# A change to a kernel

A Trainium2 kernel in Tile for eight cores. Each change is traced through the code before it is run; then its result is given, and at the end why.

## The inputs

From the reference program:

~~~python
kernel_name = 'mk_xattn_seq_d2_seqx_r2_c9be3d'
~~~

The reference program's inputs, by name, type and shape, before any split over the cores:

~~~text
x: bfloat16 [8, 100, 512]
ctx_1024: bfloat16 [8, 722, 512]
L0_xattn_wq: bfloat16 [512, 512]
L0_xattn_bq: bfloat16 [512]
L0_xattn_wk: bfloat16 [512, 512]
L0_xattn_bk: bfloat16 [512]
L0_xattn_wv: bfloat16 [512, 512]
L0_xattn_bv: bfloat16 [512]
L0_xattn_wo: bfloat16 [512, 512]
L0_xattn_bo: bfloat16 [512]
L0_xattn_ln1_g: bfloat16 [512]
L0_xattn_ln1_b: bfloat16 [512]
L0_xattn_ln2_g: bfloat16 [512]
L0_xattn_ln2_b: bfloat16 [512]
L0_xattn_w1: bfloat16 [512, 2048]
L0_xattn_b1: bfloat16 [2048]
L0_xattn_w2: bfloat16 [2048, 512]
L0_xattn_b2: bfloat16 [512]
L1_xattn_Wq: bfloat16 [512, 1024]
L1_xattn_Wk: bfloat16 [512, 1024]
L1_xattn_Wv: bfloat16 [512, 1024]
L1_xattn_Wfc: bfloat16 [1024, 512]
L1_xattn_gamma: bfloat16 [512]
L1_xattn_beta: bfloat16 [512]
~~~

## The kernel

This version passes the check below.

~~~python
from concourse import mybir
from concourse.libnrt import PhysicalAddress, get_dma_mask_from_physical, logical_to_physical_core_id
BF = mybir.dt.bfloat16
F32 = mybir.dt.float32
ACT = mybir.ActivationFunctionType
OP = mybir.AluOpType
AX = mybir.AxisListType
ENG = mybir.EngineType
SQ, SK, E = 100, 722, 512
SKP = 768
KT = 6
KN = [128] * 5 + [82]
TABLE = "natural_log_exp_and_others"
def input_shard_spec():
    b = ("core_a", "core_b", "hbm")
    return {"x": (b, None, None), "ctx_1024": (b, None, None)}
def kernel(tc, ins, outs):
    nc = tc.nc
    from contextlib import ExitStack
    from itertools import chain
    with ExitStack() as es:
        cst = es.enter_context(tc.sbuf_pool(name="cst", bufs=1))
        wk_ = es.enter_context(tc.sbuf_pool(name="work", bufs=3))
        pools = {}
        def psum(wide, narrow):
            if pools:
                pools["stack"].close()
            st = pools["stack"] = es.enter_context(ExitStack())
            pools["p1"] = st.enter_context(tc.psum_pool(name=f"p{wide}{len(names)}", bufs=wide, reuse_waits="tile"))
            pools["s"] = st.enter_context(tc.psum_pool(name=f"s{wide}{len(names)}", bufs=narrow, reuse_waits="tile"))
            names.append(wide)
        names = []
        es.enter_context(tc.manual_schedule(engines={ENG.PE, ENG.Activation, ENG.DVE, ENG.SP}))
        psum(2, 4)
        def T(shape, dt, name):
            return cst.tile(shape, dt, name=name)
        def P1T():
            return pools["p1"].tile([128, 2, 512], F32, name="p1")
        def S(shape=(128, 512), dt=F32):
            return pools["s"].tile(list(shape), dt, name="s")
        craw = T([128, KT, E], BF, "craw")
        xs = T([128, E], BF, "xs")
        ctx = ins["ctx_1024"]
        nc.sync.dma_start(out=craw[:, 0, :], in_=ctx[0, 0:128, :])
        nc.scalar.dma_start(out=craw[:, 1, :], in_=ctx[0, 128:256, :])
        nc.scalar.dma_start(out=craw[:, 2, :], in_=ctx[0, 256:384, :])
        nc.scalar.dma_start(out=craw[:, 3:5, :], in_=ctx[0, 384:640, :].rearrange("(t p) d -> p t d", p=128))
        def wtile(key, kt, n):
            return T([128, kt, n], BF, "w_" + key), ins[key][:, :].rearrange("(k p) n -> p k n", p=128)
        wk, wk_d = wtile("L0_xattn_wk", 4, 512)
        wq, wq_d = wtile("L0_xattn_wq", 4, 512)
        wv, wv_d = wtile("L0_xattn_wv", 4, 512)
        wo, wo_d = wtile("L0_xattn_wo", 4, 512)
        w1, w1_d = wtile("L0_xattn_w1", 4, 2048)
        w2, w2_d = wtile("L0_xattn_w2", 16, 512)
        Wk = [T([128, 4, 512], BF, f"Wk{i}") for i in range(2)]
        Wk_d = ins["L1_xattn_Wk"][:, :].rearrange("(k p) n -> p k n", p=128)
        Wq, Wq_d = wtile("L1_xattn_Wq", 4, 1024)
        Wv, Wv_d = wtile("L1_xattn_Wv", 4, 1024)
        Wf, Wf_d = wtile("L1_xattn_Wfc", 8, 512)
        for i in range(2):
            nc.sync.dma_start(out=Wv[:, 2 * i : 2 * i + 2, 0:512], in_=Wv_d[:, 2 * i : 2 * i + 2, 0:512])
        nc.sync.dma_start(out=craw[:82, 5, :], in_=ctx[0, 640:722, :])
        nc.sync.dma_start(out=xs[:SQ, :], in_=ins["x"][0, :, :])
        nc.sync.dma_start(out=Wk[0][:], in_=Wk_d[:, :, 0:512])
        nc.sync.dma_start(out=wk[:], in_=wk_d)
        prmA = T([8, 128], BF, "prmA")
        prmC = T([12, 128], BF, "prmC")
        prmB = T([24, 128], BF, "prmB")
        for i, nme in enumerate(["ln1_g", "ln1_b"]):
            nc.scalar.dma_start(out=prmA[4 * i : 4 * i + 4, :], in_=ins["L0_xattn_" + nme][:].rearrange("(a b) -> a b", b=128))
        nc.scalar.preload_act_table_set(TABLE)
        ident = T([128, 128], BF, "ident")
        nc.gpsimd.memset(ident[:], 0.0)
        nc.gpsimd.affine_select(
            out=ident[:], in_=ident[:], compare_op=OP.not_equal, fill=1.0, base=0, pattern=[[-1, 128]], channel_multiplier=1
        )
        ones = T([1, 128], BF, "ones")
        nc.gpsimd.memset(ones[:], 1.0)
        eps_t = {}
        for e in (1e-5, 1e-6):
            t = T([128, 1], F32, "eps%d" % len(eps_t))
            nc.gpsimd.memset(t[:], e)
            eps_t[e] = t
        mv = T([128, KT + 1, 2], F32, "mv")
        nc.gpsimd.memset(mv[:], 1.0)
        cn = T([128, KT, E], BF, "cn")
        nc.gpsimd.memset(cn[64:128, 5, :], 0.0)
        for i, nme in enumerate(["bk", "bq", "bv"]):
            nc.gpsimd.dma_start(out=prmC[4 * i : 4 * i + 4, :], in_=ins["L0_xattn_" + nme][:].rearrange("(a b) -> a b", b=128))
        def bload(key):
            t = T([128, E], BF, "b_" + key)
            nc.gpsimd.dma_start(out=t[:], in_=ins[key][:].partition_broadcast(128))
            return t
        for i, (nme, r0, nr) in enumerate([("ln2_g", 0, 4), ("ln2_b", 4, 4), ("b1", 8, 16)]):
            nc.gpsimd.dma_start(out=prmB[r0 : r0 + nr, :], in_=ins["L0_xattn_" + nme][:].rearrange("(a b) -> a b", b=128))
        K0T = T([128, 4, SKP], BF, "K0T")
        QP = 112
        Q0T = T([128, 4, QP], BF, "Q0T")
        V0 = T([128, KT, 16, 33], BF, "V0")
        K1T = T([128, 8, SKP], BF, "K1T")
        V1 = T([128, KT, 16, 65], BF, "V1")
        Q1T = T([128, 8, QP], BF, "Q1T")
        nc.gpsimd.memset(Q0T[:, :, SQ:QP], 0.0)
        nc.gpsimd.memset(Q1T[:, :, SQ:QP], 0.0)
        nc.gpsimd.memset(K1T[:, :, SK:SKP], 0.0)
        nc.gpsimd.memset(V0[:, :, :, 32:33], 1.0)
        nc.gpsimd.memset(V1[:, :, :, 64:65], 1.0)
        sel1 = T([128, 128], BF, "sel1")
        nc.gpsimd.memset(sel1[:], 0.0)
        for r in range(2):
            nc.gpsimd.memset(sel1[64 * r : 64 * r + 1, :], 1.0)
        NM = 4
        ms = []
        for i in range(NM):
            m = T([128, 128], BF, f"m{i}")
            nc.gpsimd.memset(m[:], 0.0)
            ms.append(m)
        NP = 4
        pTs = []
        for i in range(NP):
            p = T([128, 2, KT, 128], BF, f"pT{i}")
            nc.gpsimd.memset(p[:, :, :, SQ:128], 0.0)
            pTs.append(p)
        xps = []
        for i in range(3):
            t = T([QP, 2, SKP], BF, f"xp{i}")
            nc.gpsimd.memset(t[:, :, SK:SKP], 0.0)
            xps.append(t)
        def rstd_of(out, var, eps):
            nc.scalar.activation(out, var, ACT.Ln, bias=eps_t[eps][: var.shape[0], :])
            nc.scalar.activation(out, out, ACT.Exp, scale=-0.5)
        PARTS = [(0, 256), (256, 256)]
        every = [T([128, 8, w], BF, f"every{c0}") for c0, w in PARTS]
        for t in every:
            nc.gpsimd.memset(t[:SQ], 0.0)
        rows = T([1, 2, E], BF, "rows")
        nc.gpsimd.dma_start(out=rows[:, 0, :], in_=ins["L0_xattn_bo"][:].unsqueeze(0))
        b2B = bload("L0_xattn_b2")
        gaB = bload("L1_xattn_gamma")
        beB = bload("L1_xattn_beta")
        st = T([128, KT + 1, 6], F32, "st")
        rs = T([128, KT + 1, 1], F32, "rs")
        xn = T([128, E], BF, "xn")
        cT = T([128, 4, SK], BF, "cT")
        nT = craw[:].rearrange("p t e -> p (t e)").rearrange("p (d k) -> p d k", d=4)
        cnT = T([128, KT, 4, 128], BF, "cnT")
        def ln_stats(i, src, n):
            nc.vector.bn_stats(st[:n, i, :], src)
            nc.vector.bn_aggr(mv[:n, i, :], st[:n, i, :])
        def ln_apply(i, dst, src, n):
            nc.vector.tensor_scalar(dst, src, mv[:n, i, 0:1], rs[:n, i, :], OP.subtract, OP.mult)
        def raw_tr(t):
            n = KN[t]
            ps = S((128, 4, 128), BF)
            for d in range(4):
                nc.tensor.transpose(ps[:, d, :n], craw[:n, t, d * 128 : (d + 1) * 128], ident[:n, :n])
            (nc.vector.tensor_copy if t < 2 else nc.scalar.copy)(cT[:, :, t * 128 : t * 128 + n], ps[:, :, :n])
        def crossbar(t0, t1):
            nc.sync.dma_start_transpose(
                out=cnT[:, t0:t1].rearrange("p t d r -> p (t d) r"), in_=cn[:, t0:t1, :].rearrange("p t e -> p (t e)")
            )
        def affine(t0, d, act=False):
            dst = nT[:, d, t0 * 128 : t0 * 128 + 256].rearrange("p (t r) -> p t r", r=128)
            src = cnT[:, t0 : t0 + 2, d, :]
            if act:
                nc.scalar.activation(dst, src, ACT.Identity, bias=B1[:, d : d + 1], scale=G1[:, d : d + 1])
            else:
                nc.vector.tensor_scalar(dst, src, G1[:, d : d + 1], B1[:, d : d + 1], OP.mult, OP.add)
        def transp4(dst, src, scale, bias):
            ps = S((128, 4, 128), BF)
            for d in range(4):
                nc.tensor.transpose(ps[:, d, :SQ], src[:SQ, d * 128 : (d + 1) * 128], ident[:SQ, :SQ])
            for d in range(4):
                nc.vector.tensor_scalar(
                    dst[:, d, :], ps[:, d, :SQ], scale[:, d : d + 1], bias[:, d : d + 1], OP.mult, OP.add
                )
        def kproj(ps, j, w, src, hf):
            for d in range(4):
                yield nc.tensor.matmul(
                    ps, w[:, d, j * 128 : (j + 1) * 128], src[:, d, hf * 361 : hf * 361 + 361], start=d == 0, stop=d == 3
                )
        def vproj(ps, t, w, src, c0):
            for d in range(4):
                yield nc.tensor.matmul(
                    ps, src[:, d, t * 128 : t * 128 + KN[t]], w[:, d, c0 : c0 + 512], start=d == 0, stop=d == 3
                )
        def run(g):
            for _ in g:
                pass
        def k1_full(j):
            ps = P1T()
            for hf in range(2):
                run(kproj(ps[:, hf, :361], j % 4, Wk[j // 4], cT, hf))
            nc.scalar.copy(K1T[:, j, 0:SK].rearrange("p (h k) -> p h k", h=2), ps[:, :, :361])
        def bank(wide):
            if wide is None:
                return S()
            return P1T()[:, 0, :] if wide is True else wide
        onv = [False]
        def evac(dst, src):
            (nc.vector.tensor_copy if onv[0] else nc.scalar.copy)(dst, src)
        def k1_half(j, hf, wide=None):
            ps = bank(wide)
            yield from kproj(ps[:, :361], j % 4, Wk[j // 4], cT, hf)
            evac(K1T[:, j, hf * 361 : hf * 361 + 361], ps[:, :361])
        def k0_half(j, hf, wide=None):
            ps = bank(wide)
            yield from kproj(ps[:, :361], j, wk, nT, hf)
            if onv[0]:
                nc.vector.tensor_scalar(
                    K0T[:, j, hf * 361 : hf * 361 + 361], ps[:, :361], BK[:, j : j + 1], None, OP.add
                )
            else:
                nc.scalar.activation(
                    K0T[:, j, hf * 361 : hf * 361 + 361], ps[:, :361], ACT.Identity, bias=BK[:, j : j + 1]
                )
        def v1_half(t, hf, wide=None):
            n = KN[t]
            ps = bank(wide)
            yield from vproj(ps[:n, :], t, Wv, cT, hf * 512)
            evac(V1[:n, t, hf * 8 : hf * 8 + 8, 0:64], ps[:n, :].rearrange("p (h e) -> p h e", e=64))
        def v0_one(t, _, wide=None):
            n = KN[t]
            ps = bank(wide)
            yield from vproj(ps[:n, :], t, wv, nT, 0)
            evac(V0[:n, t, :, 0:32], ps[:n, :].rearrange("p (h e) -> p h e", e=32))
        def q_proj(dst, w, src, g, bias, n=4):
            ps = S((128, 4, 128), F32)
            for j in range(n):
                for d in range(4):
                    nc.tensor.matmul(
                        ps[:, j, :SQ], w[:, d, (g + j) * 128 : (g + j + 1) * 128], src[:, d, :], start=d == 0, stop=d == 3
                    )
            if bias is None:
                nc.scalar.mul(dst[:, g : g + n, :SQ], ps[:, :n, :SQ], SC1)
            else:
                nc.vector.scalar_tensor_tensor(
                    dst[:, g : g + 4, :SQ],
                    ps[:, :, :SQ],
                    SC0,
                    bias.unsqueeze(2).to_broadcast([128, 4, SQ]),
                    OP.mult,
                    OP.add,
                )
        fill = []
        def unit(wide=None):
            f, a, b = fill.pop(0)
            return f(a, b, wide)
        def filler(k=1, on=False):
            onv[0] = on
            for _ in range(k):
                if fill:
                    run(unit())
            onv[0] = False
        warm = T([128, 512], BF, "warm")
        nc.vector.memset(warm[:], 0.0)
        wps = S()
        for i in range(5):
            nc.tensor.matmul(wps[:], warm[:, 0:128], warm[:])
        ln_stats(0, craw[:, 0, :], 128)
        raw_tr(0)
        raw_tr(1)
        ln_stats(1, craw[:, 1, :], 128)
        rstd_of(rs[:, 0:2, 0], mv[:, 0:2, 1], 1e-5)
        run(v1_half(0, 0))
        raw_tr(2)
        run(v1_half(1, 0))
        ln_stats(2, craw[:, 2, :], 128)
        for t in range(2):
            ln_apply(t, cn[:, t, :], craw[:, t, :], 128)
        crossbar(0, 2)
        nc.sync.dma_start(out=wq[:], in_=wq_d)
        ln_stats(3, craw[:, 3, :], 128)
        raw_tr(3)
        rstd_of(rs[:, 2:4, 0], mv[:, 2:4, 1], 1e-5)
        raw_tr(4)
        ln_stats(4, craw[:, 4, :], 128)
        for t in range(2, 4):
            ln_apply(t, cn[:, t, :], craw[:, t, :], 128)
        crossbar(2, 4)
        nc.sync.dma_start(out=wv[:], in_=wv_d)
        run(v1_half(2, 0))
        raw_tr(5)
        ln_stats(5, craw[:82, 5, :], 82)
        rstd_of(rs[:, 4:6, 0], mv[:, 4:6, 1], 1e-5)
        run(v1_half(3, 0))
        pA_ps = S((128, 32), BF)
        nc.tensor.transpose(pA_ps[:, :8], prmA[:8, :], ident[:8, :8])
        nc.tensor.transpose(pA_ps[:, 8:20], prmC[:12, :], ident[:12, :12])
        ln_stats(6, xs[:SQ, :], SQ)
        rstd_of(rs[:, 6:7, 0], mv[:, 6:7, 1], 1e-5)
        ln_apply(4, cn[:, 4, :], craw[:, 4, :], 128)
        ln_apply(5, cn[:82, 5, :], craw[:82, 5, :], 82)
        crossbar(4, 6)
        PA = T([128, 20], F32, "PA")
        nc.vector.tensor_copy(PA[:], pA_ps[:, :20])
        G1, B1, BK, BQ, BV = [PA[:, 4 * i : 4 * i + 4] for i in range(5)]
        SC0, SC1 = 1.0 / 32**0.5, 1.0 / 8.0
        nc.sync.dma_start(out=Wk[1][:], in_=Wk_d[:, :, 512:1024])
        nc.sync.dma_start(out=Wv[:, :, 512:1024], in_=Wv_d[:, :, 512:1024])
        nc.sync.dma_start(out=wo[:], in_=wo_d)
        for i in range(4):
            nc.sync.dma_start(out=w1[:, :, 512 * i : 512 * i + 512], in_=w1_d[:, :, 512 * i : 512 * i + 512])
        ln_apply(6, xn[:SQ, :], xs[:SQ, :], SQ)
        nc.vector.tensor_scalar(BQ, BQ, SC0, None, OP.mult)
        run(v1_half(4, 0))
        run(v1_half(5, 0))
        for d in range(4):
            affine(0, d)
        k1_full(0)
        xnT = T([128, 4, SQ], BF, "xnT")
        transp4(xnT, xn, G1, B1)
        for d in range(4):
            affine(2, d)
        k1_full(1)
        for d in range(4):
            affine(4, d, d % 2)
        k1_full(2)
        psum(3, 2)
        run(k0_half(0, 0))
        run(k0_half(0, 1))
        q_proj(Q0T, wq, xnT, 0, BQ)
        run(k1_half(3, 0))
        OT0 = T([128, 4, SQ], BF, "OT0")
        neg1 = T([128, 2], F32, "neg1")
        nc.gpsimd.memset(neg1[:], -1.0)
        class Attn:
            def __init__(self, L):
                self.L = L
                self.QT, self.KT_, self.V, self.OT = (Q0T, K0T, V0, OT0) if L == 0 else (Q1T, K1T, V1, None)
                self.dh = 32 if L == 0 else 64
                self.R = 4 if L == 0 else 2
                self.sel = None if L == 0 else sel1
                self.copy = nc.scalar.copy if L else nc.vector.tensor_copy
                self.mT = {}
                self.oq = None
                self.ready = None
                self.OTs = {}
                self.done = []
                self.n = 0
            def loc(self, p, k):
                h = 2 * p + k
                return h // self.R, (h % self.R) * self.dh
            def p1(self, p, k):
                j, a = self.loc(p, k)
                m = ms[p % NM]
                tl = P1T()
                for hf in range(2):
                    yield nc.tensor.matmul(
                        tl[:SQ, hf, :361],
                        self.QT[a : a + self.dh, j, :SQ],
                        self.KT_[a : a + self.dh, j, hf * 361 : hf * 361 + 361],
                    )
                nc.vector.tensor_reduce(m[:SQ, a : a + 1], tl[:SQ, :, :361], AX.XY, OP.max, negate=True)
            def mt(self, p, ps):
                m = ms[p % NM]
                nc.tensor.transpose(ps[:, :SQ], m[:SQ, :], ident[:SQ, :SQ])
            def mt_copy(self, p, ps):
                mT = wk_.tile([128, SQ], BF, name="mT")
                self.copy(mT[:], ps[:, :SQ])
                self.mT[p] = mT
            def mtfin(self, p, upto=8, copy=None):
                ps = S((128, 3, 128), BF)
                mo = cst.tile([128, 3, SQ], BF, name=f"mo{self.n}")
                self.n += 1
                lo = hi = 1
                if p is not None:
                    nc.tensor.transpose(ps[:, 0, :SQ], ms[p % NM][:SQ, :], ident[:SQ, :SQ])
                    self.mT[p] = mo[:, 0, :]
                    lo = 0
                for j, oq in [x for x in self.done if x[0] <= upto]:
                    nc.tensor.transpose(ps[:, hi, :SQ], oq[:SQ].rearrange("p h e -> p (h e)"), ident[:SQ, :SQ])
                    self.OTs[j] = mo[:, hi, :]
                    hi += 1
                self.done = [x for x in self.done if x[0] > upto]
                (copy or self.copy)(mo[:, lo:hi, :], ps[:, lo:hi, :SQ])
            def p2(self, p, k, h, s=None):
                j, a = self.loc(p, k)
                dh = self.dh
                k0, k1 = ((0, 3, 6) if k and not self.L else (0, 2, 6))[h : h + 2]
                n = k1 - k0
                if s is None:
                    s = S()
                for i in range(n):
                    kt = k0 + i
                    yield nc.tensor.matmul(
                        s[:, i * SQ : (i + 1) * SQ],
                        self.KT_[a : a + dh, j, kt * 128 : kt * 128 + 128],
                        self.QT[a : a + dh, j, :SQ],
                        start=i == 0,
                        stop=False,
                    )
                yield nc.tensor.matmul(
                    s[:, : n * SQ],
                    self.sel[a : a + dh, :],
                    self.mT[p][a : a + dh, :].unsqueeze(1).to_broadcast([dh, n, SQ]),
                    start=False,
                    stop=True,
                )
                nc.scalar.activation(
                    pTs[p % NP][:, k, k0:k1, :SQ],
                    s[:, : n * SQ].rearrange("p (k q) -> p k q", q=SQ),
                    ACT.Exp,
                )
            def av(self, p, bank=None):
                dh = self.dh
                w = dh + 1
                if bank is None:
                    bank = S()
                o = bank[:, : 2 * w].rearrange("p (k e) -> p k e", k=2)
                ready, self.ready = self.ready, None
                if ready:
                    ft = bank[:, 256:320].bitcast(BF)
                    self.fin_tr(ready, ft)
                for k in (1, 0):
                    h = 2 * p + k
                    for kt in range(KT):
                        n = KN[kt]
                        nc.tensor.matmul(
                            o[:, k, :], pTs[p % NP][:n, k, kt, :], self.V[:n, kt, h, :], start=kt == 0, stop=kt == KT - 1
                        )
                ri = wk_.tile([128, 2], F32, name="ri")
                if self.L and p < 5:
                    os = wk_.tile([128, 2, w], F32, name="os")
                    nc.scalar.copy(os[:SQ], o[:SQ])
                    oq = T([128, 2, dh], BF, f"oqd{p}")
                    nc.gpsimd.tensor_tensor(ri[:SQ, :], os[:SQ, :, dh], neg1[:SQ, :], OP.pow)
                    nc.gpsimd.tensor_tensor(
                        oq[:SQ], os[:SQ, :, 0:dh], ri[:SQ, :].unsqueeze(2).to_broadcast([SQ, 2, dh]), OP.mult
                    )
                    self.done.append((p, oq))
                    return
                if self.L:
                    nc.vector.reciprocal(ri[:SQ, :], o[:SQ, :, dh])
                    oq = T([128, 2, dh], BF, f"oqd{p}")
                    nc.vector.tensor_tensor(
                        oq[:SQ], o[:SQ, :, 0:dh], ri[:SQ, :].unsqueeze(2).to_broadcast([SQ, 2, dh]), OP.mult
                    )
                    self.done.append((p, oq))
                    return
                nc.vector.reciprocal(ri[:SQ, :], o[:SQ, :, dh])
                if p % 2 == 0:
                    self.oq = wk_.tile([128, 4, dh], BF, name="oq0")
                c = 2 * (p % 2)
                nc.vector.tensor_tensor(
                    self.oq[:SQ, c : c + 2, :],
                    o[:SQ, :, 0:dh],
                    ri[:SQ, :].unsqueeze(2).to_broadcast([SQ, 2, dh]),
                    OP.mult,
                )
                if p % 2:
                    self.ready = (p // 2, self.oq)
                if ready:
                    self.fin_copy(ready, ft)
            def fin_tr(self, ready, ps):
                nc.tensor.transpose(ps[:, :SQ], ready[1][:SQ].rearrange("p h e -> p (h e)"), ident[:SQ, :SQ])
            def fin_copy(self, ready, ps):
                j = ready[0]
                nc.vector.tensor_scalar(self.OT[:, j, :], ps[:, :SQ], BV[:, j : j + 1], None, OP.add)
            def fin(self):
                ready, self.ready = self.ready, None
                ps = S((128, 128), BF)
                self.fin_tr(ready, ps)
                self.fin_copy(ready, ps)
        def inter(*gens):
            gens = [g for g in gens if g is not None]
            while gens:
                for g in list(gens):
                    try:
                        next(g)
                    except StopIteration:
                        gens.remove(g)
        def step(*gens, n=1):
            for _ in range(n):
                for g in gens:
                    next(g, None)
        fill += [(k0_half, 1, 0), (k0_half, 1, 1)] + [(v0_one, t, 0) for t in range(KT)]
        fill += [(k0_half, j, hf) for j in (2, 3) for hf in range(2)]
        fill += [(k1_half, 3, 1)] + [(k1_half, j, hf) for j in range(4, 8) for hf in range(2)]
        fill += [(v1_half, t, 1) for t in range(KT)]
        A = Attn(0)
        mx = [T([128, 2], F32, f"mx{i}") for i in range(4)]
        def scores(b):
            tl = [P1T(), P1T()]
            for hf in range(2):
                for k in range(2):
                    j, a = A.loc(b, k)
                    nc.tensor.matmul(
                        tl[k][:QP, hf, :361],
                        A.QT[a : a + A.dh, j, :],
                        A.KT_[a : a + A.dh, j, hf * 361 : hf * 361 + 361],
                    )
            for k in range(2):
                nc.vector.tensor_reduce(mx[b % 4][:QP, k : k + 1], tl[k][:QP, :, :361], AX.XY, OP.max, negate=True)
            return tl
        def expo(b, k, tl):
            nc.scalar.activation(
                xps[b % 3][:, k, 0:SK].rearrange("p (h c) -> p h c", h=2),
                tl[k][:QP, :, :361],
                ACT.Exp,
                bias=mx[b % 4][:QP, k : k + 1],
            )
        def transpose(b, k0, k1):
            nc.sync.dma_start_transpose(
                out=pTs[b % NP][:, k0:k1].rearrange("p h k q -> p (h k) q")[:, :, :QP],
                in_=xps[b % 3][:, k0:k1, :].rearrange("p h k -> p (h k)"),
            )
        def fin():
            if A.ready:
                A.fin()
        def w2_load(b):
            nc.sync.dma_start(out=w2[:, 2 * b : 2 * b + 2, :], in_=w2_d[:, 2 * b : 2 * b + 2, :])
        def second(b, tl):
            expo(b, 1, tl)
            transpose(b, 1, 2)
            if not A.L and b < 5:
                w2_load(b)
        prev = None
        for b in range(8):
            d = b - 3
            if b:
                filler(1)
                second(b - 1, prev)
                if d >= 0:
                    A.av(d)
                else:
                    filler(1, True)
            prev = scores(b)
            if b == 0:
                run(unit(True))
            elif b < 4:
                filler(1)
            if b == 7:
                psum(2, 4)
            expo(b, 0, prev)
            transpose(b, 0, 1)
            if b == 0:
                filler(1)
        second(7, prev)
        for b in range(5, 8):
            w2_load(b)
        nc.sync.dma_start(out=Wq[:], in_=Wq_d)
        nc.sync.dma_start(out=Wf[:], in_=Wf_d)
        A.av(5)
        filler(1)
        filler(1, True)
        filler(1)
        A.av(6)
        psx = P1T()
        psx = psx[:, 0, :]
        nc.tensor.matmul(psx[:SQ, :], ident[:SQ, :SQ], xs[:SQ, :], start=True, stop=False)
        nc.tensor.matmul(psx[:SQ, :], ones[0:1, :SQ], rows[0:1, 0, :], start=False, stop=False)
        for j in range(3):
            nc.tensor.matmul(psx[:SQ, :], OT0[:, j, :], wo[:, j, :], start=False, stop=False)
        A.av(7)
        filler(1)
        A.fin()
        filler(1)
        nc.tensor.matmul(psx[:SQ, :], OT0[:, 3, :], wo[:, 3, :], start=False, stop=True)
        PB = T([128, 24], F32, "PB")
        st2 = T([128, 6], F32, "st2")
        mv2 = T([128, 2], F32, "mv2")
        rs2 = T([128, 1], F32, "rs2")
        yn = T([128, E], BF, "yn")
        nc.vector.bn_stats(st2[:SQ, :], psx[:SQ, :])
        nc.vector.bn_aggr(mv2[:SQ, :], st2[:SQ, :])
        rstd_of(rs2[:SQ, :], mv2[:SQ, 1:2], 1e-5)
        pB_ps = S((128, 24), BF)
        nc.tensor.transpose(pB_ps[:, :24], prmB[:24, :], ident[:24, :24])
        nc.vector.tensor_copy(PB[:], pB_ps[:, :24])
        filler(2)
        G2, B2, BH = PB[:, 0:4], PB[:, 4:8], PB[:, 8:24]
        nc.vector.tensor_scalar(yn[:SQ, :], psx[:SQ, :], mv2[:SQ, 0:1], rs2[:SQ, :], OP.subtract, OP.mult)
        ynT = T([128, 4, SQ], BF, "ynT")
        nc.scalar.preload_act_table(ACT.Gelu)
        transp4(ynT, yn, G2, B2)
        filler(1)
        x1b = T([128, E], BF, "x1b")
        nc.vector.tensor_tensor(x1b[:SQ, :], psx[:SQ, :], b2B[:SQ, :], OP.add)
        hT = T([128, 16, SQ], BF, "hT")
        for g in range(4):
            ps = S((128, 4, 128))
            for j in range(4):
                i = 4 * g + j
                for d in range(4):
                    nc.tensor.matmul(
                        ps[:, j, :SQ], w1[:, d, i * 128 : (i + 1) * 128], ynT[:, d, :], start=d == 0, stop=d == 3
                    )
            for j in range(4):
                i = 4 * g + j
                nc.scalar.activation(hT[:, i, :], ps[:, j, :SQ], ACT.Gelu, bias=BH[:, i : i + 1])
        ps = [S((128, 2, 128)) for _ in range(2)]
        for d in range(4):
            nc.tensor.matmul(
                ps[d // 2][:, d % 2, :SQ], x1b[:SQ, d * 128 : (d + 1) * 128], ident[:SQ, :SQ], start=d % 2 == 0, stop=False
            )
        for i in range(16):
            for d in range(4):
                nc.tensor.matmul(
                    ps[d // 2][:, d % 2, :SQ],
                    w2[:, i, d * 128 : (d + 1) * 128],
                    hT[:, i, :],
                    start=False,
                    stop=i == 15 and d % 2 == 1,
                )
        nc.scalar.preload_act_table_set(TABLE)
        x2T = T([128, 4, SQ], BF, "x2T")
        nc.vector.tensor_copy(x2T[:, 0:2, :], ps[0][:, :, :SQ])
        nc.scalar.copy(x2T[:, 2:4, :], ps[1][:, :, :SQ])
        filler(1)
        q_proj(Q1T, Wq, x2T, 0, None, 1)
        q_proj(Q1T, Wq, x2T, 1, None, 3)
        psum(3, 2)
        ND, HOLD = 5, 7
        A = Attn(1)
        def hold(late):
            for t in every:
                nc.gpsimd.tensor_copy(t[:SQ, 0, 0:4], late[:SQ, 0:4])
        def fc(j):
            nc.tensor.matmul(psz[:SQ, :], A.OTs[j], Wf[:, j, :], start=False, stop=j == 7)
        def section(b, c, mid=None):
            pa, pb = (A.p1(b, 0), A.p1(b, 1)) if b < 8 else (iter(()), iter(()))
            if c >= 0:
                s10, s00, x, y = S(), S(), S(), S()
                s11, s01 = (x, y) if b < 9 else (y, x)
                q10, q00, q11, q01 = A.p2(c, 1, 0, s10), A.p2(c, 0, 0, s00), A.p2(c, 1, 1, s11), A.p2(c, 0, 1, s01)
            else:
                q10 = q00 = q11 = q01 = iter(())
            step(pa)
            step(q10, n=4)
            step(pa, pa)
            step(q11, n=4)
            step(q00, n=2)
            step(q11)
            step(q00, n=2)
            step(q11)
            if mid:
                mid()
            step(q01, n=4)
            step(pb)
            step(q01)
            step(pb, pb)
            return q01
        for b in range(8):
            c, d = b - 2, b - 3
            if 0 < b <= ND:
                second(b - 1, prev)
            if b < ND:
                prev = scores(b)
                if d >= 0:
                    A.av(d)
                if b == 0:
                    q_proj(Q1T, Wq, x2T, 4, None)
                    filler(1, True)
                filler(1)
                if b == ND - 1:
                    psum(2, 4)
                expo(b, 0, prev)
                transpose(b, 0, 1)
                continue
            last = section(b, c if c >= ND else -1)
            if b > ND:
                A.mtfin(b - 1, d - 2)
            step(last)
            if d >= 0:
                A.av(d)
            if b == HOLD:
                hold(A.mT[b - 1])
        step(section(8, 6, lambda: A.mtfin(7, 3, nc.vector.tensor_copy)))
        step(section(9, 7))
        pw = P1T()
        psz = P1T()
        psz = psz[:, 0, :]
        A.av(5, pw[:, 0, :])
        A.av(6)
        A.av(7)
        for d in range(4):
            nc.tensor.matmul(psz[:SQ, d * 128 : (d + 1) * 128], x2T[:, d, :], ident[:], start=d == 0, stop=False)
        fc(0)
        fc(1)
        A.mtfin(None, 5)
        fc(2)
        fc(3)
        A.mtfin(None)
        fc(4)
        fc(5)
        fc(6)
        fc(7)
        st3 = T([128, 6], F32, "st3")
        mv3 = T([128, 2], F32, "mv3")
        rs3 = T([128, 1], F32, "rs3")
        nc.vector.bn_stats(st3[:SQ, :], psz[:SQ, :])
        nc.vector.bn_aggr(mv3[:SQ, :], st3[:SQ, :])
        rstd_of(rs3[:SQ, :], mv3[:SQ, 1:2], 1e-6)
        zn = T([128, E], F32, "zn")
        mine = [T([128, w], BF, f"mine{c0}") for c0, w in PARTS]
        for (c0, w), m in zip(PARTS, mine):
            c = slice(c0, c0 + w)
            nc.vector.scalar_tensor_tensor(
                zn[:SQ, c], psz[:SQ, c], mv3[:SQ, 0:1], gaB[:SQ, c], OP.subtract, OP.mult
            )
            nc.vector.scalar_tensor_tensor(m[:SQ, :], zn[:SQ, c], rs3[:SQ, :], beB[:SQ, c], OP.mult, OP.add)
        with tc.collective(
            replica_groups=[list(range(8))], shared_outs=[t[:SQ] for t in every], sems=len(PARTS)
        ) as cc:
            recv = cc.sems
            for arm in tc.SwitchCoreId([ENG.Pool]):
                rank = arm.logical % 8
                root = logical_to_physical_core_id(arm.logical - rank, arm.node_id_4, trn_type="TRN2")
                if rank:
                    to = PhysicalAddress.from_phys(root)
                    for i, m in enumerate(mine):
                        cc.remote_dma(
                            every[i][:SQ, rank, :],
                            m[:SQ, :],
                            remote_sem=recv[i],
                            pid=to.pnc,
                            routing_id=to.rid,
                            dma_engine_mask=get_dma_mask_from_physical(arm.pa.phys, root),
                        )
                else:
                    cc.wait_entry_barrier(synchronizes=[t[:SQ] for t in every])
                    inc = 0
                    for r in range(1, 8):
                        src = logical_to_physical_core_id(arm.logical + r, arm.node_id_4, trn_type="TRN2")
                        inc += bin(get_dma_mask_from_physical(src, root)).count("1")
                    for i, t in enumerate(every):
                        cc.wait_inc(recv[i], inc, acquire=[t[:SQ]])
        out = outs[0]
        for (c0, w), m in zip(PARTS, mine):
            nc.scalar.dma_start(out=out[0, :, c0 : c0 + w], in_=m[:SQ, :])
        for (c0, w), t in zip(PARTS, every):
            nc.sync.dma_start(out=out[1:8, :, c0 : c0 + w].rearrange("r p f -> p r f"), in_=t[:SQ, 1:8, :])
~~~

## The check

Each version is built for the chip and then run in the instruction-level simulator with its race detector on. The run must end, and the outputs must be finite and agree with the reference within bounds. A version can fail by a data race, a semaphore race, a deadlock, NaN or inf, wrong values, a read of memory that it has not written, or a refusal by the build. The simulator fills memory that was never written with NaN and refuses most reads of bytes that still belong to an earlier tile. Tile gives a tile its slot at its first write; tiles of one tag take their slots in the order in which the code first writes them, while other ready work may be reordered; a deadlock over slots is found when the kernel is built. The race detector takes semaphore waits and drains, with what follows from them, as order. Queue order serves between TensorE's matmuls and transposes, except in the row-tile case below; on another engine it does not order a compute instruction's write after an earlier compute instruction's read, whatever the distance. It also counts as data races, when nothing orders them, two engines on one PSUM bank and 32-partition quadrant, reads included; two matmuls from different row tiles of one tiling mode into one bank and quadrant; and two Pool instructions in which different Q7 cores both read or both write the same 16 partitions, the cores being counted from each operand's start partition. A wait on an engine's compute instruction covers its earlier compute instructions. Most reads of SBUF or PSUM bytes last written under another tensor's name are refused, padding included.

## Change 1, to the kernel above

~~~diff
--- before.py
+++ after.py
@@ -483,9 +483,9 @@
         mx = [T([128, 2], F32, f"mx{i}") for i in range(4)]
         def scores(b):
             tl = [P1T(), P1T()]
-            for hf in range(2):
-                for k in range(2):
-                    j, a = A.loc(b, k)
+            for k in range(2):
+                j, a = A.loc(b, k)
+                for hf in range(2):
                     nc.tensor.matmul(
                         tl[k][:QP, hf, :361],
                         A.QT[a : a + A.dh, j, :],
@@ -518,24 +518,20 @@
                 w2_load(b)
         prev = None
         for b in range(8):
-            d = b - 3
             if b:
-                filler(1)
                 second(b - 1, prev)
-                if d >= 0:
-                    A.av(d)
-                else:
-                    filler(1, True)
             prev = scores(b)
-            if b == 0:
-                run(unit(True))
-            elif b < 4:
-                filler(1)
-            if b == 7:
-                psum(2, 4)
             expo(b, 0, prev)
             transpose(b, 0, 1)
             if b == 0:
+                run(unit(True))
+            if b >= 3:
+                A.av(b - 3)
+            filler(1)
+            if b in (1, 2):
+                filler(1, True)
+                filler(1)
+            if b == 3:
                 filler(1)
         second(7, prev)
         for b in range(5, 8):
@@ -544,6 +540,7 @@
         nc.sync.dma_start(out=Wf[:], in_=Wf_d)
         A.av(5)
         filler(1)
+        psum(2, 4)
         filler(1, True)
         filler(1)
         A.av(6)
@@ -648,17 +645,17 @@
                 second(b - 1, prev)
             if b < ND:
                 prev = scores(b)
-                if d >= 0:
-                    A.av(d)
                 if b == 0:
                     q_proj(Q1T, Wq, x2T, 4, None)
                     filler(1, True)
-                filler(1)
-                if b == ND - 1:
-                    psum(2, 4)
                 expo(b, 0, prev)
                 transpose(b, 0, 1)
+                if d >= 0:
+                    A.av(d)
+                filler(1, b % 2 == 0)
                 continue
+            if b == ND + 2:
+                psum(2, 4)
             last = section(b, c if c >= ND else -1)
             if b > ND:
                 A.mtfin(b - 1, d - 2)
~~~

### Trace

1. Hunks in order.
- `scores`: the loops swap, `k` outer and `hf` inner. Touches the two `P1T` tiles, and `QT`/`KT_` reads.
- Layer-0 loop: the leading `filler(1)` and the `av`/filler block before `scores` go. `expo` and `transpose` move forward, `av(b-3)` and the fillers come after them, and `psum(2, 4)` at b == 7 goes. Touches tags p1 and s, `fill`, `pTs`, `xps`, `mx`.
- After the loop: `psum(2, 4)` now stands after `A.av(5)` and one filler.
- Layer-1 loop: `av(d)` moves behind `transpose`. The filler moves there too and uses DVE for even b. `psum(2, 4)` moves from b == 4 to just before `section` at b == 7.

2. `scores` matmuls. For b = 0 in layer 0, k=0 has j=0, a=0 and k=1 has j=0, a=32. The new order is tl[0] hf0, tl[0] hf1, tl[1] hf0, tl[1] hf1. First writes are still tl[0] then tl[1]. Could two row tiles meet in one bank? `tl[k][:QP, hf, :361]` puts each (k, hf) in its own 2 KiB bank (512 fp32), and each k keeps one `a`. In layer 1 a is 0 or 64, again one per tile. Each matmul is its own group, so no later matmul's bit clearing loses a partial sum. A slot's earlier tile was read by DVE or ACT before release, so a different row tile arrives only behind that wait. The separate tiles close the question.

3. Fill list, 27 units: 0-1 `k0_half` j=1; 2-7 `v0_one`; 8-9 `k0` j=2; 10-11 `k0` j=3; 12 `k1(3,1)`; 13-20 `k1` j=4..7; 21-26 `v1_half(t,1)`.
New consumption in layer 0:
- b=0: `unit(True)` and one filler, units 0,1.
- b=1: three, units 2-4. b=2: three, units 5-7.
- b=3: two, units 8,9. b=4: unit 10; b=5: 11; b=6: 12; b=7: 13.
Total 14. The old loop consumed 2, 3, 3, 2, 1, 1, 1, 1, also 14.

4. Is any consumer now ahead of its producer? `loc` gives j = b // 2 in layer 0.
- `scores(2)` needs j=1, units 0,1, done at b=0.
- placeholder It runs before the b=3 fillers, which are only units 8,9.
- `scores(4)` needs units 8,9, done at b=3. `scores(6)` needs 10,11, done by b=5.
Every read has its write earlier in the code.

5. Remaining units. After the layer-0 loop come three (14-16), two around `av(7)`/`fin` (17,18), `filler(2)` (19,20), one (21), and one before `q_proj(Q1T...)` (22). Layer 1: b=0 takes 23 and 24, b=1 takes 25, b=2 takes 26; b=3,4 find the list empty and `if fill` skips. Layer-1 `scores(b)` uses j=b up to 4 and `p1` uses 5..7; units 12-20 were all issued before layer 1. `V1` heads 0-7 come from the early `v1_half(t, 0)`; heads 8-15 are complete after b=2. `av(0)` comes at b=3. Closed.

6. Engine of the evacuations. `filler(1, b % 2 == 0)` makes units 24 and 26 evacuate by `nc.vector.tensor_copy` from PSUM to bf16 SBUF. The Trainium skill's PSUM page allows VectorE to read PSUM, and the narrow-write rule concerns PSUM destinations only. `onv` is reset at the end of `filler`, so `unit(True)` at b=0 uses ACT with `BK`, written long before. Legal.

7. P1 slots in layer 0, 3 slots of two banks. b=0: scores takes 2 tiles, `unit(True)` the third. b=1: `second(0, prev)` issues `expo(0, 1)`, the last reader of tl[1]; `expo(0, 0)` was issued at b=0. Then `scores(1)` takes two tiles. Could PE wait on an ACT instruction that sits behind PE's own later work? Every reader of tiles b-1 precedes `scores(b)` in code. At b=7 the same holds, and `second(7, prev)` follows with no further P1 request before it. No cycle.

8. S slots in layer 0, now 2 through b=7 (the old switch to 4 fell after `scores(7)`). b=3: `av(0)` takes one, its DVE reads follow within `av`, then two fillers take one each with their evacuation inside. At b=7 `av(4)` and one filler do likewise. Never more than one S tile has readers still to come in code, so two slots suffice.
`av` with `ready`: `ft = bank[:, 256:320]` against o at columns 0..65. The transposes clear bits before the o groups start, and `fin_copy` reads data, not bits. Disjoint and unchanged.

9. `psum(2, 4)` after `av(5)` and a filler. Are old tiles still wanted? prev of b=7 is last read by `second(7, prev)`, earlier. The `av(5)` bank is read inside `av(5)`; what remains is `self.ready`, an SBUF tile. New S banks 4,5 overlay the old third P1 slot, whose readers are all earlier. `psx` is then taken from the new pool, as later code expects. The switch counts stay equal, `len(names)` keeps pool names distinct, and both layouts total 8 banks.

10. `pTs` values, NP = 4. `transpose(b, 0, 1)` writes `pTs[b % 4]` before `av(b-3)`. At b=4 it overwrites slot 0, last read by `av(0)`, issued at b=3. At b=7 slot 3 was read by `av(0+3)` at b=6. `av(b-3)` reads slot (b-3)%4, different from b%4. `second(b-1)` writes the other head of b-1, also another slot. `xps` period 3: `expo(3,0)` overwrites `xps[0]`, whose transposes were issued at b=0 and b=1. `mx` period 4 has the same kind of margin. All DMA transposes stay on SP, one transposing stream.

11. Layer-1 slots. b=0: scores (2 P1), `q_proj` S, filler S, expo, filler S; each S is evacuated before the next. b=3: scores, expo, transpose, `av(0)`. b=4: same with `av(1)`; slot 0 of `pTs` was read at b=3. b=5: `second(4, prev)`, then `section(5, -1)` because c=3 < ND; `pa` and `pb` take P1 tiles and end in a reduce each; `av(2)` one S. b=6: c=4, again -1; `mtfin(5, 1)` one S, `av(3)` one S. Does anything there need four S? `s10, s00, x, y = S(), S(), S(), S()` runs only for c >= 0, and the first such section is b=7 with c=5.

12. `psum(2, 4)` at b == ND + 2 = 7 stands before `section(7, 5)`, so those four S tiles come from the 4-wide pool. The `p1` generators call `P1T()` lazily at the first `step`, also in the new pool. The old pool has no pending accessor: `av(3)` and both reduces of b=6 precede. `mtfin(6, 2)` follows q10, q00 and q11, which end in their `Exp`; q01 is still unfinished, but it holds one slot of four. Section 8 and 9 meet the same pools as before.

13. `mtfin` contents. At b=6 done holds 0,1,2 and takes 0,1: columns 0..2 all written, fits three. b=7 takes 2; section 8 takes 3; later 4,5 then 6,7. The moves of `av(0)`, `av(1)` do not alter this. `A.mT[5]` exists before `section(7, 5)`. `wk_` tags os and ri (3 buffers) keep their order of first writes.

14. Weighing. No producer, slot or pool switch is left behind its user; no shape or operand changes. The riskiest change is the late `psum(2, 4)` in layer 1, since a 2-slot S pool would deadlock a full section; `A` sections before b=7 get `c if c >= ND else -1`, and the switch precedes `section(7, 5)`. The forecast is that the version passes.

Verdict before the run: it passes the check (chance of passing: 93 in 100).

### Result

The version passed the check.

## Why change 1 passed

A near version deadlocked:

~~~text
concourse.bass_interp.DeadlockException: Deadlock detected!
Core 0, ins I-688, BassTilePoolBoundary (release boundary of pool p31) from kernel.py::27 deadlocked waiting for instruction I-720, InstActivation from kernel.py::498 to complete in instruction I-688
Core 0, ins I-688, BassTilePoolBoundary (release boundary of pool p31) from kernel.py::27 deadlocked waiting for instruction I-2683, BassTileRelease from test.py::541 to start in instruction I-688
Core 0, ins I-689, BassTilePoolBoundary (alloc boundary of pool p22) from kernel.py::29 deadlocked waiting for instruction I-688, BassTilePoolBoundary (release boundary of pool p31) from kernel.py::27 to start in instruction I-689
[cut]
~~~

From that version to this one:

~~~diff
--- before.py
+++ after.py
@@ -524,6 +524,4 @@
             expo(b, 0, prev)
             transpose(b, 0, 1)
-            if b == 7:
-                psum(2, 4)
             if b == 0:
                 run(unit(True))
@@ -543,4 +541,5 @@
         A.av(5)
         filler(1)
+        psum(2, 4)
         filler(1, True)
         filler(1)
@@ -652,10 +651,10 @@
                 expo(b, 0, prev)
                 transpose(b, 0, 1)
-                if b == ND - 1:
-                    psum(2, 4)
                 if d >= 0:
                     A.av(d)
                 filler(1, b % 2 == 0)
                 continue
+            if b == ND + 2:
+                psum(2, 4)
             last = section(b, c if c >= ND else -1)
             if b > ND:
~~~

A PSUM pool's release boundary waits for every access of its tiles, those later in the code included. The message shows this: "release boundary of pool p31" waits for `InstActivation` I-720, and "alloc boundary of pool p22" waits for that release. The names follow from `f"p{wide}{len(names)}"`: p31 is the first `psum(3, 2)`, p22 the layer-0 switch after it.

The near version switched at b == 7 after `transpose(b, 0, 1)`, with `expo(7, 1, prev)` still to come in `second(7, prev)`. In between, `A.av(4)` and `filler(1)` took S tiles from the new pool. The filler is `k1_half` 4,0, evacuated by `nc.scalar.copy`. That copy precedes the expo on ACT and needs PE matmuls that wait for the new pool, so the cycle closes. Line 498, counted from the diff's `@@ -483,9 +483,9 @@`, is the `nc.scalar.activation` of `expo`; I-720 comes after the boundary I-688, and the only `expo` on a p31 tile after the switch is `expo(7, 1, prev)`.

The passing version puts `psum(2, 4)` after `second(7, prev)`, `A.av(5)` and a filler. In layer 1 it stands at `b == ND + 2`, after `second(4, prev)` at b = 5. The near version's layer-1 switch had the same shape: `A.av(1)` issues `nc.scalar.copy(os[:SQ], o[:SQ])` before `expo(4, 1)` (not reached by a run).

In the original kernel both switches came after `av` and the filler; `expo`, `transpose` and `second` followed before the next PSUM tile.

On a chip. No chip run of this version is shown, and a pass in the simulator leaves that open.

The trace in hindsight. The forecast was right. Steps 9 and 12 decided it: they ask whether the old pool still has readers and close with `second(7, prev)` and the finished layer-1 reads.

Step 14 is false in "a 2-slot S pool would deadlock a full section". In `section`, q10 reaches its `Exp` within its four steps before q11 starts, and q11 and q00 both end before q01 starts. At most two S tiles have readers to come, so the code shows no cycle with two slots (not run). The switch's danger lies in pending `prev` readers. The filler counts recount correctly: 14 consumed in each layer-0 loop.

Step 9's bank numbers 4,5 rest on a guess at the allocator's layout. The pass settles the slot doubts for this build only.

To carry over. When a pool switch or the work around it moves, list the closing pool's tiles that still have a reader later in the code. Then check that no tile of the new pool is needed, ahead of that reader on its engine's queue, before the reader can run.
